# Scheduling of the embedding's ScalarE share between the attention steps

A Trainium2 kernel in raw Bass, reviewed for correctness before it was run.

## The reference

~~~python
import numpy as np
import jax
import jax.numpy as jnp
def _softmax(x, axis=-1):
    return jax.nn.softmax(x, axis=axis)
def _gelu(x):
    return jax.nn.gelu(x, approximate=True)
def _silu(x):
    return jax.nn.silu(x)
def _sigmoid(x):
    return jax.nn.sigmoid(x)
def _layernorm(x, axis=-1, eps=1e-05):
    m = jnp.mean(x, axis=axis, keepdims=True)
    v = jnp.var(x, axis=axis, keepdims=True)
    return (x - m) / jnp.sqrt(v + eps)
def _scatter_add(tgt, idx, src, axis=0):
    return tgt.at[idx].add(src)
def _segment_sum(src, seg, n):
    return jax.ops.segment_sum(src, seg, n)
kernel_name = 'mk_early_fusion_d1_tok_img1024_r4_fcc297'
def setup_inputs(seed: int=0):
    np.random.seed(seed)
    _w = jnp.asarray
    def _rec_inputs():
        import jax
        import jax.numpy as jnp
        _rk = jax.random.key(seed)
        x = -0.00016672 + 0.999947 * jax.random.normal(jax.random.fold_in(_rk, 1), (32, 96, 96, 3), jnp.float32)
        txt = -3.39011e-05 + 0.925824 * jax.random.normal(jax.random.fold_in(_rk, 2), (32, 77, 256), jnp.float32)
        return (x, txt)
    x, txt = _rec_inputs()
    def _L0_tok_setup():
        import jax, jax.numpy as jnp
        import numpy as np
        B, H, W_IMG, C = (64, 96, 96, 3)
        P1, P2 = (16, 16)
        DIM_OUT = 256
        DIM_PATCH = P1 * P2 * C
        def patchify(x, p1, p2):
            bb, s1, s2, d = x.shape
            n1, n2 = (s1 // p1, s2 // p2)
            x = x.reshape(bb, n1, p1, n2, p2, d)
            x = x.transpose(0, 1, 3, 2, 4, 5)
            return (x.reshape(bb, n1 * n2, p1 * p2 * d), [n1, n2])
        key = jax.random.key(seed)
        k1, k2 = jax.random.split(key)
        x = jax.random.normal(k1, (B, H, W_IMG, C), dtype=jnp.float32)
        limit = float(np.sqrt(6.0 / (DIM_PATCH + DIM_OUT)))
        W = jax.random.uniform(k2, (DIM_OUT, DIM_PATCH), dtype=jnp.float32, minval=-limit, maxval=limit)
        b = jnp.zeros((DIM_OUT,), dtype=jnp.float32)
        return {'x': x, 'W': W, 'b': b}
    _L0_tok_all = _L0_tok_setup()
    _L0_tok_in = {k: v for k, v in _L0_tok_all.items() if k in ('W', 'b')}
    del _L0_tok_all
    def _L0_attn_setup():
        import jax, jax.numpy as jnp
        import numpy as np
        B, T, C, NH = (32, 128, 256, 16)
        DH = C // NH
        def _rope_tables(seq_len, dim):
            inv = 1.0 / 10000.0 ** (np.arange(0, dim, 2, dtype=np.float32) / dim)
            freqs = np.arange(seq_len, dtype=np.float32)[:, None] * inv[None, :]
            return (jnp.asarray(np.cos(freqs)), jnp.asarray(np.sin(freqs)))
        def _apply_rope(x, cos, sin):
            b, t, h, d = x.shape
            d2 = d // 2
            xv = x.reshape(b, t, h, d2, 2)
            x0, x1 = (xv[..., 0], xv[..., 1])
            c = cos[None, :t, None, :]
            s = sin[None, :t, None, :]
            o0 = x0 * c - x1 * s
            o1 = x0 * s + x1 * c
            return jnp.stack([o0, o1], axis=-1).reshape(b, t, h, d)
        key = jax.random.key(seed)
        ks = jax.random.split(key, 5)
        scale = 0.02
        return {'x': jax.random.normal(ks[0], (B, T, C), dtype=jnp.float32), 'Wq': jax.random.normal(ks[1], (C, C), dtype=jnp.float32) * scale, 'Wk': jax.random.normal(ks[2], (C, C), dtype=jnp.float32) * scale, 'Wv': jax.random.normal(ks[3], (C, C), dtype=jnp.float32) * scale, 'Wo': jax.random.normal(ks[4], (C, C), dtype=jnp.float32) * scale}
    _L0_attn_all = _L0_attn_setup()
    _L0_attn_in = {k: v for k, v in _L0_attn_all.items() if k in ('Wq', 'Wk', 'Wv', 'Wo')}
    del _L0_attn_all
    def _L0_ffn_setup():
        import jax, jax.numpy as jnp
        import numpy as np
        T, Z, D_DIM = (8, 512, 256)
        N_EXP, P_SLOT, H = (64, 32, 256)
        LN_EPS = 1e-05
        key = jax.random.key(seed)
        k = jax.random.split(key, 5)
        s = 0.02
        return {'x': jax.random.normal(k[0], (T, Z, D_DIM), dtype=jnp.float32), 'phi_w': jax.random.normal(k[1], (N_EXP * P_SLOT, D_DIM), dtype=jnp.float32) * s, 'phi_b': jax.random.normal(k[2], (N_EXP * P_SLOT,), dtype=jnp.float32) * s, 'expert_w': jax.random.normal(k[3], (N_EXP, D_DIM, H), dtype=jnp.float32) * s, 'expert_b': jax.random.normal(k[4], (N_EXP, H), dtype=jnp.float32) * s}
    _L0_ffn_all = _L0_ffn_setup()
    _L0_ffn_in = {k: v for k, v in _L0_ffn_all.items() if k in ('phi_w', 'phi_b', 'expert_w', 'expert_b')}
    del _L0_ffn_all
    return {'x': x, 'txt': txt, 'L0_tok_W': _L0_tok_in['W'], 'L0_tok_b': _L0_tok_in['b'], 'L0_attn_Wq': _L0_attn_in['Wq'], 'L0_attn_Wk': _L0_attn_in['Wk'], 'L0_attn_Wv': _L0_attn_in['Wv'], 'L0_attn_Wo': _L0_attn_in['Wo'], 'L0_ffn_phi_w': _L0_ffn_in['phi_w'], 'L0_ffn_phi_b': _L0_ffn_in['phi_b'], 'L0_ffn_expert_w': _L0_ffn_in['expert_w'], 'L0_ffn_expert_b': _L0_ffn_in['expert_b']}
def reference(x, txt, L0_tok_W, L0_tok_b, L0_attn_Wq, L0_attn_Wk, L0_attn_Wv, L0_attn_Wo, L0_ffn_phi_w, L0_ffn_phi_b, L0_ffn_expert_w, L0_ffn_expert_b):
    import jax
    import jax.numpy as jnp
    def _L0_tok_ref(x, W, b):
        import jax, jax.numpy as jnp
        import numpy as np
        B, H, W_IMG, C = (64, 96, 96, 3)
        P1, P2 = (16, 16)
        DIM_OUT = 256
        DIM_PATCH = P1 * P2 * C
        def patchify(x, p1, p2):
            bb, s1, s2, d = x.shape
            n1, n2 = (s1 // p1, s2 // p2)
            x = x.reshape(bb, n1, p1, n2, p2, d)
            x = x.transpose(0, 1, 3, 2, 4, 5)
            return (x.reshape(bb, n1 * n2, p1 * p2 * d), [n1, n2])
        patches, n_list = patchify(x, P1, P2)
        out = jnp.einsum('bnk,ok->bno', patches, W) + b
        return out
    def _L0_attn_ref(x, Wq, Wk, Wv, Wo):
        import jax, jax.numpy as jnp
        import numpy as np
        B, T, C, NH = (32, 128, 256, 16)
        DH = C // NH
        def _rope_tables(seq_len, dim):
            inv = 1.0 / 10000.0 ** (np.arange(0, dim, 2, dtype=np.float32) / dim)
            freqs = np.arange(seq_len, dtype=np.float32)[:, None] * inv[None, :]
            return (jnp.asarray(np.cos(freqs)), jnp.asarray(np.sin(freqs)))
        def _apply_rope(x, cos, sin):
            b, t, h, d = x.shape
            d2 = d // 2
            xv = x.reshape(b, t, h, d2, 2)
            x0, x1 = (xv[..., 0], xv[..., 1])
            c = cos[None, :t, None, :]
            s = sin[None, :t, None, :]
            o0 = x0 * c - x1 * s
            o1 = x0 * s + x1 * c
            return jnp.stack([o0, o1], axis=-1).reshape(b, t, h, d)
        b, t, c = x.shape
        cos, sin = _rope_tables(t, DH)
        q = (x @ Wq.T).reshape(b, t, NH, DH)
        k = (x @ Wk.T).reshape(b, t, NH, DH)
        v = (x @ Wv.T).reshape(b, t, NH, DH)
        q = _apply_rope(q, cos, sin)
        k = _apply_rope(k, cos, sin)
        q = q.transpose(0, 2, 1, 3)
        k = k.transpose(0, 2, 1, 3)
        v = v.transpose(0, 2, 1, 3)
        att = jnp.einsum('bhqd,bhkd->bhqk', q.astype(jnp.float32), k.astype(jnp.float32))
        att = att * DH ** (-0.5)
        att = jax.nn.softmax(att, axis=-1).astype(v.dtype)
        out = jnp.einsum('bhqk,bhkd->bhqd', att, v)
        out = out.transpose(0, 2, 1, 3).reshape(b, t, c)
        return out @ Wo.T
    def _L0_ffn_ref(x, phi_w, phi_b, expert_w, expert_b):
        import jax, jax.numpy as jnp
        import numpy as np
        T, Z, D_DIM = (8, 512, 256)
        N_EXP, P_SLOT, H = (64, 32, 256)
        LN_EPS = 1e-05
        t, z, d = x.shape
        n = expert_w.shape[0]
        p = phi_w.shape[0] // n
        logits = (jnp.einsum('tzd,ed->tze', x, phi_w) + phi_b).reshape(t, z, n, p)
        D = jax.nn.softmax(logits, axis=3)
        C = jax.nn.softmax(logits, axis=2)
        X_tilde = jnp.einsum('tznp,tzd->npd', D, x)
        X_tilde = jnp.clip(X_tilde, -33000.0, 65000.0)
        mu = jnp.mean(X_tilde, axis=-1, keepdims=True)
        var = jnp.mean(jnp.square(X_tilde - mu), axis=-1, keepdims=True)
        X_tilde = (X_tilde - mu) * jax.lax.rsqrt(var + LN_EPS)
        X_tilde = jnp.tanh(X_tilde)
        Y_tilde = jnp.einsum('npd,ndH->npH', X_tilde, expert_w) + expert_b[:, None, :]
        Y = jnp.einsum('tznp,npH->tzH', C, Y_tilde)
        return Y
    h = _L0_tok_ref(x, L0_tok_W, L0_tok_b)
    h = jnp.concatenate([h, txt], axis=1)
    h = h + _L0_attn_ref(_layernorm(h, axis=-1), L0_attn_Wq, L0_attn_Wk, L0_attn_Wv, L0_attn_Wo)
    h = h + _L0_ffn_ref(_layernorm(h, axis=-1), L0_ffn_phi_w, L0_ffn_phi_b, L0_ffn_expert_w, L0_ffn_expert_b)
    return h
_drawn_inputs = setup_inputs
def setup_inputs(seed=0):
    import zlib
    import numpy as np
    out = dict(_drawn_inputs(seed))
    spreads = {'L0_tok_b': (0.0, 0.1)}
    factors = {'L0_attn_Wq': 8.0, 'L0_attn_Wk': 8.0, 'L0_ffn_phi_b': 31.073}
    for name, (base, spread) in spreads.items():
        noise = np.random.default_rng([zlib.crc32(name.encode()), seed]).standard_normal(out[name].shape)
        drawn = base * np.exp(spread * noise) if base else spread * noise
        out[name] = jnp.asarray(drawn.astype(out[name].dtype))
    for name, factor in factors.items():
        out[name] = (out[name] * factor).astype(out[name].dtype)
    return out
~~~

## The kernel before

This version passed the check below.

Parts that the change does not touch are left out, as marked.

~~~python
import numpy as np
import concourse.bass as bass
from concourse import mybir
from contextlib import ExitStack
F32 = mybir.dt.float32
F32R = mybir.dt.float32r
ALU = mybir.AluOpType
ACT = mybir.ActivationFunctionType
AX_X = mybir.AxisListType.X
BATCH, PATCHES, WORDS, C = 32, 36, 77, 256
T = PATCHES + WORDS
TOKENS = BATCH * T
PDIM = 16 * 16 * 3
KP = PDIM // 128
KC = C // 128
HEADS, DH = 16, 16
EXPERTS, SLOTS = 64, 32
E = EXPERTS * SLOTS
EB = E // 128
EPB = 128 // SLOTS
EPS = 1e-5
CLIP_LO, CLIP_HI = -33000.0, 65000.0
GH = 4
GROUPS = HEADS // GH
FULL_TILES = TOKENS // 128
SHORT = TOKENS - FULL_TILES * 128
TILES = FULL_TILES + 1
COMBINE_RING = 4
TG = 4
# ... lines 30 to 44 left out
def embed(nc, ctx, lasting, patches, wt, bias_row, emb, loads, identity, ident):
    tiles = BATCH * PATCHES // 128
    BANKS = 4
    turn = {-4: range(0, 1), -3: range(1, 3), -2: range(3, 6), -1: range(6, tiles), 0: range(0)}
    sb = lambda name, shape, dt=F32: ctx.enter_context(nc.sbuf_tensor(f"embed_{name}", shape, dt, side="right"))
    sem = lambda name: lasting.enter_context(nc.semaphore(f"embed_{name}"))
# ... lines 51 to 55 left out
    with ExitStack() as banks:
        acc = [banks.enter_context(nc.psum_tensor(f"embed_acc{i}", [128, 512], F32)) for i in range(BANKS)]
# ... lines 58 to 135 left out
def attend(nc, ctx, lasting, embedded, emb_out, begun, ident_in, first_tile, emb, txt, rope_cos, rope_sin, identity, ident, wqk, wv, wo, phi, slot_bias, phi_parts, h2):
    e_sync, e_vector, e_gpsimd, e_scalar, e_tensor = embedded
    emb_sb, emb_ready = first_tile
    (wqk_hi, wqk_lo), (wv_hi, wv_lo), (wo_hi, wo_lo) = wqk, wv, wo
    sb = lambda name, shape, dt=F32: ctx.enter_context(nc.sbuf_tensor(f"attend_{name}", shape, dt))
    pb = lambda name, shape: ctx.enter_context(nc.psum_tensor(f"attend_{name}", shape, F32))
    sem = lambda name: lasting.enter_context(nc.semaphore(f"attend_{name}"))
# ... lines 143 to 167 left out
    PIECES = 4
# ... lines 169 to 179 left out
    HALF = GROUPS // 2
# ... lines 181 to 197 left out
    def wait_for(eng, which, n):
        if not isinstance(n, int) or n > 0:
            eng.wait_ge(which, val(n))
    def steps(eng, step, enter, follow, last=BATCH + 2):
        def straight(b):
            step(b, lambda n: (b + n) // 2, b % 2, [0 <= b + n < BATCH for n in (3, 2, 1, 0, -1, -2)])
# ... lines 204 to 210 left out
        for b in range(BATCH - 3, last):
            straight(b)
            follow(eng, b)
    def sync(sp, follow):
        def load(dst, ld, b, par):
            sp.dma_start(dst[par][0:PATCHES, :], emb[bass.ds(val(b * PATCHES), PATCHES), :]).then_inc(ld[par], 16)
# ... lines 217 to 229 left out
            if b == -1:
                sp.dma_start(phi_drop[:], phi[0:1, 1].broadcast_to([128, E])).then_inc(phi_in, 16)
                sp.dma_start(phi_raw[:, 0], phi[:, 0]).then_inc(phi_in, 16)
                sp.dma_start(phi_raw[0:112, 1], phi[1:113, 1]).then_inc(phi_in, 16)
                sp.dma_start(phi_raw[112:127, 1], phi[113:128, 1]).then_inc(phi_in, 16)
                sp.dma_start(phi_raw[127:128, 1], slot_bias).then_inc(phi_in, 16)
            if b <= 0:
                e_sync(sp, b)
            if b == -3:
                sp.wait_ge(emb_out[0], 16)
            if b == -2:
                sp.wait_ge(emb_out[1], 16)
            if b == 0:
                sp.wait_ge(emb_out[2], 16 * (BATCH * PATCHES // 128 - 2))
            step(b, None, b % 2, [0 <= b + n < BATCH for n in (3, 2, 1, 0, -1, -2)])
        with sp.Fori(0, (BATCH - 8) // 2) as k:
            for c in (3, 4):
                step(Count(k, 2, c), None, c % 2, [True] * 6)
        for b in range(BATCH - 5, BATCH + 2):
            step(b, None, b % 2, [0 <= b + n < BATCH for n in (3, 2, 1, 0, -1, -2)])
            follow(sp, b)
    def vector(dve, follow, rest):
        e_vector(dve, -5)
        nc.vector.memset(eps[:], EPS)
        nc.vector.memset(power[:], -0.5).then_inc(consts, 1)
        for i in range(2):
            nc.vector.memset(vp[i][:], 0.0).then_inc(values_clear, 1)
        dve.wait_ge(values_clear, 2)
        for i in range(2):
            nc.vector.memset(vp[i][:, :, DH:DH + 1], 1.0).then_inc(pads_ok, 1)
        def finish(b):
            dve.wait_ge(o_ps_ok, val(b))
            nc.vector.reciprocal(rz[:], o_ps[:, :, :, DH]).then_inc(rz_ok, 1)
            dve.wait_ge(rz_ok, val(b))
            wait_for(dve, ont_ps_ok, b - 1)
            nc.vector.tensor_tensor(on[:], o_ps[:, :, :, 0:DH],
                                    rz[:].unsqueeze(3).broadcast_to([T, GROUPS, GH, DH]),
                                    ALU.mult).then_inc(on_ok, 1)
        def add(b, half, par, turns):
            dve.wait_ge(wo_ok, val(b - 1))
            dve.wait_ge(v_ok, val(b + 2) if turns else BATCH)
            dve.wait_ge(hr_ld[par], val(32 * (half(-2) + 1)))
            if not isinstance(b, int) or b >= 4:
                dve.wait_ge(h2_out[par], val(16 * half(-2)))
            nc.vector.tensor_tensor(h_out[par][:], wo_ps, h_res[par][:], ALU.add).then_inc(h2_ok, 1)
        def low(b, normalises):
            dve.wait_ge(ont_hi_ok, val(b))
            dve.wait_ge(xt_hi_ok, val(b + 4) if normalises else BATCH)
            nc.vector.tensor_tensor(ont_lo[:], ont_ps, ont_hi[:].bitcast(F32), ALU.subtract).then_inc(ont_lo_ok, 1)
        def step(b, half, par, flags):
            normalises, projects, turns, scores, finishes, adds = flags
            if scores:
                dve.wait_ge(score_ok, val(b + 1))
                nc.vector.tensor_reduce(maxima[:, :, DH:DH + GROUPS],
                                        p_score[:, :, 0:GROUPS * T].rearrange("p j (g t) -> p j g t", t=T),
                                        AX_X, ALU.max, negate=True).then_inc(max_ok, 1)
            if finishes:
                finish(b)
            if scores:
                dve.wait_ge(qmax_ps_ok, val(b + 1))
                dve.wait_ge(q_ok, val(b + 1))
                wait_for(dve, shifted_ok, b)
                nc.vector.tensor_tensor(qmax[:], qt[par][:], p_q[:, 0, 0:T].unsqueeze(1).broadcast_to([128, GROUPS, T]),
                                        ALU.add).then_inc(qmax_ok, 1)
            if adds:
                add(b, half, par, turns)
            if normalises:
                dve.wait_ge(h_ld[1 - par], val(32 * (half(3) + 1)))
                nc.vector.bn_stats(stats[:], h_in[1 - par][:]).then_inc(stats_ok, 1)
                dve.drain()
                nc.vector.bn_aggr(mv[:], stats[:]).then_inc(mv_ok, 1)
                dve.wait_ge(rstd_ok, val(b + 4))
                wait_for(dve, xt_ps_ok, b + 2)
                nc.vector.tensor_scalar(xn[1 - par][:], h_in[1 - par][:], mv[:, 0:1], rstd[:], ALU.subtract,
                                        ALU.mult).then_inc(xn_ok, 1)
            if isinstance(b, int) and b < 0:
                e_vector(dve, b)
            if projects:
                dve.wait_ge(tables_in, 32)
                dve.wait_ge(qk_ok, val(b + 3))
                wait_for(dve, stack_ok, 4 * (b + 2))
                qk3 = p_qk[:].rearrange("p (h d) -> p h d", d=DH)
                nc.vector.tensor_tensor(rope_a[:], qk3, cos[:].unsqueeze(1).broadcast_to([T, 2 * HEADS, DH]),
                                        ALU.mult)
                for e in range(2):
                    last = nc.vector.tensor_tensor(
                        rope_b[:].rearrange("p h (i e) -> p h i e", e=2)[:, :, :, e],
                        qk3.rearrange("p h (i e) -> p h i e", e=2)[:, :, :, 1 - e],
                        sin[:].rearrange("p (i e) -> p i e", e=2)[:, :, e].unsqueeze(1).broadcast_to(
                            [T, 2 * HEADS, DH // 2]), ALU.mult)
                last.then_inc(rope_ok, 1)
            if finishes:
                low(b, normalises)
            if normalises:
                dve.wait_ge(xt_hi_ok, val(b + 4))
                nc.vector.tensor_tensor(xt_lo[1 - par][:], xt_ps, xt_hi[1 - par][:].bitcast(F32),
                                        ALU.subtract).then_inc(xt_lo_ok, 1)
        dve.wait_ge(stack_clear, 3 + 2 * GROUPS)
        def first_rows(acc, bias):
            nc.vector.tensor_tensor(h_in[0][0:PATCHES, :], acc[0:PATCHES, 0:C], bias[0:PATCHES], ALU.add).then_inc(h_ld[0], 16)
        e_vector(dve, -4, first_rows)
        steps(dve, step, lambda dve, b: b == 0 and e_vector(dve, b), follow, BATCH)
        rest(lambda: finish(BATCH), lambda b: add(b + 2, lambda n: (b + 2 + n) // 2, b % 2, False), lambda: low(BATCH, False))
    def gpsimd(pool, follow):
        for i in range(2):
            nc.gpsimd.memset(stack[i][:], 0.0).then_inc(stack_clear, 1)
        pool.wait_ge(stack_clear, 2)
        for i in range(2):
            for g in range(GROUPS):
                nc.gpsimd.memset(stack[i][:, 1, GH * g:GH * (g + 1), DH + g:DH + g + 1], 1.0).then_inc(stack_clear, 1)
        nc.gpsimd.memset(maxima[:], 0.0).then_inc(stack_clear, 1)
        pool.wait_ge(consts, 1)
        pool.wait_ge(stack_clear, 3 + 2 * GROUPS)
        def step(b, half, par, flags):
            normalises, projects, turns, scores, finishes, adds = flags
            if normalises:
                pool.wait_ge(mv_ok, val(b + 4))
                nc.gpsimd.tensor_tensor(mv[:, 1:2], mv[:, 1:2], eps[:], ALU.add).then_inc(var_ok, 1)
                pool.wait_ge(var_ok, val(b + 4))
                nc.gpsimd.tensor_tensor(rstd[:], mv[:, 1:2], power[:], ALU.pow).then_inc(rstd_ok, 1)
            if projects:
                pool.wait_ge(rope_ok, val(b + 3))
                if scores:
                    pool.wait_ge(k_ps_ok, val(b + 1))
                by_parity = lambda t, s: t[:, HEADS * s:HEADS * (s + 1)].rearrange("p (a j e) d -> p a j e d", j=GH, e=2)
                for s in range(2):
                    for e in range(2):
                        dst = stack[par][:, s].rearrange("p (a e j) r -> p a e j r", e=2, j=GH)[:, :, e, :, 0:DH]
                        nc.gpsimd.tensor_tensor(dst, by_parity(rope_a, s)[:, :, :, e], by_parity(rope_b, s)[:, :, :, e],
                                                ALU.add).then_inc(stack_ok, 1)
            if isinstance(b, int) and 0 <= b < PIECES:
                pool.wait_ge(phi_in, 80)
                i = b
                rows = slice(0, 128 if i < PIECES // KC else 127)
                part = slice(i * KC * E // PIECES % E, i * KC * E // PIECES % E + KC * E // PIECES)
                nc.gpsimd.tensor_tensor(piece(phi_raw, i)[rows], piece(phi_raw, i)[rows], phi_drop[rows, part],
                                        ALU.subtract).then_inc(phi_sub_ok, 1)
            if isinstance(b, int) and 1 <= b <= PIECES:
                i = b - 1
                pool.wait_ge(phi_hi_ok, i + 1)
                nc.gpsimd.tensor_tensor(piece(phi_lo, i), piece(phi_raw, i), piece(phi_hi, i).bitcast(F32),
                                        ALU.subtract).then_inc(phi_lo_ok, 1)
        e_gpsimd(pool, -4)
        steps(pool, step, e_gpsimd, follow)
    def scalar(act, follow, rest):
        act.wait_ge(begun, 16)
        act.dma_start(ident[:], identity).then_inc(ident_in, 16)
        for b in range(2):
            act.dma_start(h_in[b][PATCHES:T, :], txt[b * WORDS:(b + 1) * WORDS, :]).then_inc(h_ld[b], 16)
        act.dma_start(cos[:], rope_cos).then_inc(tables_in, 16)
        act.dma_start(sin[:], rope_sin).then_inc(tables_in, 16)
        act.wait_ge(pads_ok, 2)
        def exp_half(b, i):
            act.wait_ge(shifted_ok, val(b + 1))
            wait_for(act, pv_ok, b)
            part = slice(HALF * i, HALF * (i + 1))
            nc.scalar.activation(prob_t[:, :, part, :], p_score[:, :, HALF * T * i:HALF * T * (i + 1)].rearrange(
                "p j (g t) -> p j g t", t=T), ACT.Exp, scale=DH ** -0.5).then_inc(exp_ok, 1)
        def keep_values(b):
            act.wait_ge(pv_ok, val(b))
            wait_for(act, o_ps_ok, b - 1)
            nc.scalar.activation(ot_sb[:], ot_ps, ACT.Copy).then_inc(ot_ok, 1)
        def high(b, normalises):
            act.wait_ge(ont_ps_ok, val(b))
            act.wait_ge(xt_ps_ok, val(b + 4) if normalises else BATCH)
            wait_for(act, wo_ok, b - 1)
            nc.scalar.activation(ont_hi[:], ont_ps, ACT.Copy).then_inc(ont_hi_ok, 1)
        def step(b, half, par, flags):
            normalises, projects, turns, scores, finishes, adds = flags
            if finishes:
                keep_values(b)
            if turns:
                act.wait_ge(q_ps_ok, val(b + 2))
                wait_for(act, score_ok, b)
                nc.scalar.activation(qt[1 - par][:], p_q[:, :, 0:T], ACT.Copy).then_inc(q_ok, 1)
                act.wait_ge(v_ps_ok, val(b + 2))
                wait_for(act, wo_ok, b - 1)
                wait_for(act, pv_ok, b)
                nc.scalar.activation(vp[1 - par][:, :, 0:DH], v_ps.rearrange("p (h d) -> p h d", d=DH),
                                     ACT.Copy).then_inc(v_ok, 1)
            if turns:
                act.wait_ge(k_ps_ok, val(b + 2))
                wait_for(act, shifted_ok, b)
                nc.scalar.activation(kt[1 - par][:], p_k[:, :, 0:T], ACT.Copy).then_inc(k_ok, 1)
            if scores:
                exp_half(b, 0)
                exp_half(b, 1)
            if finishes:
                high(b, normalises)
            if normalises:
                act.wait_ge(xt_ps_ok, val(b + 4))
                wait_for(act, v_ps_ok, b + 2)
                nc.scalar.activation(xt_hi[1 - par][:], xt_ps, ACT.Copy).then_inc(xt_hi_ok, 1)
            if isinstance(b, int) and 1 <= b <= PIECES:
                i = b - 1
                act.wait_ge(phi_sub_ok, i + 1)
                nc.scalar.activation(piece(phi_hi, i), piece(phi_raw, i), ACT.Copy).then_inc(phi_hi_ok, 1)
        act.wait_ge(emb_ready, 1)
        act.dma_start(h_in[1][0:PATCHES, :], emb_sb[PATCHES:2 * PATCHES, 0]).then_inc(h_ld[1], 16)
        e_scalar(act, -4)
        steps(act, step, e_scalar, follow, BATCH)
        rest(lambda: keep_values(BATCH), lambda: high(BATCH, False))
    def tensor(pe, follow, ahead, rest):
        pe.wait_ge(pads_ok, 2)
        def score(par):
            for g in range(GROUPS):
                for j in range(GH):
                    rows = slice(32 * j, 32 * j + DH)
                    last = nc.tensor.matmul(p_score[:, j, g * T:(g + 1) * T], qt[par][rows, g, :], kt[par][rows, g, :],
                                            start=True, stop=True)
            last.then_inc(score_ok, 1)
        def shifted_score(par):
            for g in range(GROUPS):
                for j in range(GH):
                    rows = slice(32 * j, 32 * j + DH + GROUPS)
                    last = nc.tensor.matmul(p_score[:, j, g * T:(g + 1) * T], kt[par][rows, g, :], qmax[rows, g, :],
                                            start=True, stop=True)
            last.then_inc(shifted_ok, 1)
        def turn_stack(out, par, s, done):
            for g in range(GROUPS):
                last = nc.tensor.transpose(out[:, g, 0:T], stack[par][:, s, GH * g:GH * (g + 1), :], ident[0:T, 0:T])
            last.then_inc(done, 1)
        def weigh_values(par, g):
            for j in range(GH):
                last = nc.tensor.matmul(ot_ps[32 * j:32 * j + 32, g, :], vp[par][:, head_of(g, j), :],
                                        prob_t[:, j, g, :], start=True, stop=True)
            return last
        def split_product(out, hi, lo, w_hi, w_lo, terms=range(3)):
            for n in terms:
                a, w = ((hi, w_hi), (hi, w_lo), (lo, w_hi))[n]
                for k in range(KC):
                    last = nc.tensor.matmul(out, a[:, k, :], w[:, k, :], start=n == 0 and k == 0,
                                            stop=n == 2 and k == KC - 1)
            return last
        def turn_values(b, turns):
            pe.wait_ge(ot_ok, val(b))
            pe.wait_ge(rope_ok, val(b + 2) if turns else BATCH)
            for g in range(GROUPS):
                last = nc.tensor.transpose(p_qk[:, 128 * g:128 * g + 128], ot_sb[:, g, :], ident[:, :])
            last.then_inc(o_ps_ok, 1)
        def project_out(b):
            pe.wait_ge(ont_lo_ok, val(b - 1))
            split_product(wo_ps, ont_hi, ont_lo, wo_hi, wo_lo).then_inc(wo_ok, 1)
        def turn_back(b, turns):
            pe.wait_ge(on_ok, val(b))
            wait_for(pe, h2_ok, b - 1)
            pe.wait_ge(v_ok, val(b + 2) if turns else BATCH)
            for k in range(KC):
                last = nc.tensor.transpose(ont_ps[:, k, :], on[:].rearrange("p g j d -> p (g j d)")[:, 128 * k:128 * k + 128],
                                           ident[0:T, 0:T])
            last.then_inc(ont_ps_ok, 1)
        def step(b, half, par, flags):
            normalises, projects, turns, scores, finishes, adds = flags
            if scores:
                pe.wait_ge(q_ok, val(b + 1))
                pe.wait_ge(k_ok, val(b + 1))
                wait_for(pe, exp_ok, 2 * b)
                score(par)
            if finishes:
                turn_values(b, turns)
            if turns:
                pe.wait_ge(stack_ok, val(4 * (b + 2) - 2))
                wait_for(pe, qmax_ok, b)
                turn_stack(p_q, 1 - par, 0, q_ps_ok)
                pe.wait_ge(xt_lo_ok, val(b + 3) if projects else BATCH)
                wait_for(pe, ont_lo_ok, b - 1)
                split_product(v_ps, xt_hi[1 - par], xt_lo[1 - par], wv_hi, wv_lo).then_inc(v_ps_ok, 1)
            if adds:
                project_out(b)
            if scores:
                pe.wait_ge(max_ok, val(b + 1))
                pe.wait_ge(q_ok, val(b + 2) if turns else BATCH)
                nc.tensor.transpose(p_q[:, 0, 0:T], maxima[:], ident[0:T, 0:T]).then_inc(qmax_ps_ok, 1)
            if turns:
                pe.wait_ge(stack_ok, val(4 * (b + 2)))
                wait_for(pe, ot_ok, b)
                turn_stack(p_k, 1 - par, 1, k_ps_ok)
            if projects:
                pe.wait_ge(xt_lo_ok, val(b + 3))
                if finishes:
                    pe.wait_ge(on_ok, val(b))
                else:
                    wait_for(pe, rope_ok, b + 2)
                split_product(p_qk[:], xt_hi[par], xt_lo[par], wqk_hi, wqk_lo, (0,))
            if scores:
                pe.wait_ge(qmax_ok, val(b + 1))
                shifted_score(par)
            if projects:
                split_product(p_qk[:], xt_hi[par], xt_lo[par], wqk_hi, wqk_lo, (1, 2)).then_inc(qk_ok, 1)
            if finishes:
                turn_back(b, turns)
            if isinstance(b, int) and b == BATCH - 1:
                ahead()
            if normalises:
                pe.wait_ge(xn_ok, val(b + 4))
                wait_for(pe, h2_ok, b - 1)
                wait_for(pe, v_ok, b + 2)
                for k in range(KC):
                    last = nc.tensor.transpose(xt_ps[:, k, :], xn[1 - par][:, 128 * k:128 * k + 128], ident[0:T, 0:T])
                last.then_inc(xt_ps_ok, 1)
            if scores:
                if turns:
                    pe.wait_ge(k_ok, val(b + 2))
                pe.wait_ge(v_ok, val(b + 1))
                for g in range(GROUPS):
                    pe.wait_ge(exp_ok, val(2 * b + g // HALF + 1))
                    last = weigh_values(par, g)
                last.then_inc(pv_ok, 1)
        e_tensor(pe, -4)
        steps(pe, step, e_tensor, follow, BATCH)
        rest(lambda: turn_values(BATCH, False), lambda b: project_out(b + 2), lambda: turn_back(BATCH, False))
    return (sync, vector, gpsimd, scalar, tensor), (phi_lo_ok, PIECES), (qmax_ok, h2_ok, h2_out), phi_raw
def slots(nc, ctx, h2, phi, phi_raw, ident, ct_dram, ebias, wexp, w_slots, out, weights_split, attended):
    phi_hi, phi_lo = phi
    phi_lo_ok, pieces = weights_split
    qmax_ok, h2_ok, h2_out = attended
    sb = lambda name, shape, dt=F32: ctx.enter_context(nc.sbuf_tensor(f"slots_{name}", shape, dt))
    pb = lambda name, shape: ctx.enter_context(nc.psum_tensor(f"slots_{name}", shape, F32))
    sem = lambda name: ctx.enter_context(nc.semaphore(f"slots_{name}"))
    RING = 2 * TG
    NB = 4
    XB = EXPERTS // NB
    UNITS = EB // 2
    PER = UNITS // TG
    CT_STORES = 2 * EPB
    LAST = TILES - 1
    bank = lambda c: slice(c * XB, (c + 1) * XB)
    shalf = lambda i: slice(i * SLOTS // 2, (i + 1) * SLOTS // 2)
    nhalf = lambda i: slice(i * EXPERTS // 2, (i + 1) * EXPERTS // 2)
    with ExitStack() as sums:
        sums_bias = sums.enter_context(nc.sbuf_tensor("sums_bias", [128, EB, 2, C], F32))
    xacc, eb = sums_bias[:, :, 0], sums_bias[:, :, 1]
    y_parts = sb("y_parts", [128, EB, 2, C], F32R)
    y_hi, y_lo = y_parts[:, :, 0], y_parts[:, :, 1]
    behind = [sb(f"disp{i}", [128, EXPERTS, SLOTS]) for i in range(TG + 1, RING)]
    with ExitStack() as first:
        group = [first.enter_context(nc.sbuf_tensor(f"slots_disp{i}", [128, EXPERTS, SLOTS], F32)) for i in range(TG, 0, -1)]
    hi, lo = [[sb(f"{part}{i}", [128, EB, 128], F32R) for i in range(2)] for part in ("hi", "lo")]
    ct = [sb(f"ct{i}", [128, EB, 128]) for i in range(2)]
    disp = [sb("disp0", [128, EXPERTS, SLOTS]), *group[::-1], *behind]
    h_t = [sb(f"h_t{i}", [128, C]) for i in range(2)]
    xn = [sb(f"xn{i}", [128, C + 1]) for i in range(2)]
    x = [sb(f"x{i}", [128, C]) for i in range(RING)]
    stats, mv, rstd, power = sb("stats", [128, 6]), sb("mv", [128, 2]), sb("rstd", [128, 1]), sb("power", [128, 1])
    eps = sb("eps", [128, 1])
    xt_hi, xt_lo = sb("xt_hi", [128, KC, 128], F32R), sb("xt_lo", [128, KC, 128], F32R)
    short_x = sb("short_x", [128, KC, SHORT])
    dmax, cmax = sb("dmax", [128, EXPERTS]), sb("cmax", [128, SLOTS])
    dsum, csum = sb("dsum", [128, 2, EXPERTS]), sb("csum", [128, 2, SLOTS])
    comb = [sb(f"comb{i}", [128, SLOTS, EXPERTS]) for i in range(2)]
    e_stats, e_mv, e_rstd = sb("e_stats", [128, EB, 6]), sb("e_mv", [128, EB, 2]), sb("e_rstd", [128, EB])
    e_power = sb("e_power", [128, EB])
    part_sum = [sb(f"part_sum{i}", [128, 2, C]) for i in range(2)]
    logits = pb("logits", [128, EXPERTS, SLOTS])
    p_turn = [pb(f"p_turn{i}", [128, 4, 128]) for i in range(2)]
    p_sum = [pb(f"p_sum{i}", [128, 2, C]) for i in range(2)]
    w = w_slots + [disp[i][:].rearrange("p n s -> p (n s)").rearrange("p (j k c) -> p j k c", j=EPB, k=KC)
                   for i in (5, 6, 7, 0)]
    WRING = len(w)
    xst = [t[:, 0:C].rearrange("p (k c) -> p k c", k=KC) for t in xn]
    y = [t[:] for t in h_t]
    flat = logits[:].rearrange("p n s -> p (n s)")
    p_t = [flat[:, 512 * i:512 * i + 256].rearrange("p (k c) -> p k c", k=KC) for i in range(2)]
    p_y = [flat[:, 512 * (2 + i):512 * (2 + i) + C] for i in range(2)]
    as_weights = lambda t: t.rearrange("p (b c) -> p b c", c=128)
    raw = ([as_weights(comb[i][:].rearrange("p s n -> p (s n)")) for i in (1, 0)] + [ct[i][:] for i in (1, 0)])
    h_res = [x[i] for i in (5, 6, 7, 0)]
    o = [sb(f"o{i}", [128, C]) for i in range(2)]
    p_o = [p_turn[i][:].rearrange("p b c -> p (b c)") for i in range(2)]
    QUARTERS = 128 // SHORT
    short_disp, short_comb = disp[0][:, 0:EXPERTS // QUARTERS, :], comb[0][:, 0:SLOTS // QUARTERS, :]
    short_in = sem("short_in")
    consts = sem("consts")
    h_ld, ct_st = [sem("h_ld0"), sem("h_ld1")], [sem("ct_st0"), sem("ct_st1")]
    stats_ok, mv_ok, var_ok, rstd_ok, x_ok = sem("stats_ok"), sem("mv_ok"), sem("var_ok"), sem("rstd_ok"), sem("x_ok")
    xt_ps_ok, xt_hi_ok, xt_lo_ok = sem("xt_ps_ok"), sem("xt_hi_ok"), sem("xt_lo_ok")
    logit_ok, dmax_ok, dsub_ok, cmax_ok, csub_ok = sem("logit_ok"), sem("dmax_ok"), sem("dsub_ok"), sem("cmax_ok"), sem("csub_ok")
    dexp_ok, cexp_ok, dsum_ok, csum_ok = sem("dexp_ok"), sem("cexp_ok"), sem("dsum_ok"), sem("csum_ok")
    drec_ok, crec_ok, disp_ok, comb_ok = sem("drec_ok"), sem("crec_ok"), sem("disp_ok"), sem("comb_ok")
    kept_ok, copied_ok = sem("kept_ok"), sem("copied_ok")
    ct_ps_ok, ct_ok, sum_ok, acc_ok = sem("ct_ps_ok"), sem("ct_ok"), sem("sum_ok"), sem("acc_ok")
    add_ok, last_ok = sem("add_ok"), sem("last_ok")
    eb_in, w_in = sem("eb_in"), [sem(f"w_in{i}") for i in range(WRING)]
    clip_ok, e_stats_ok, e_mv_ok, e_var_ok, e_rstd_ok = sem("clip_ok"), sem("e_stats_ok"), sem("e_mv_ok"), sem("e_var_ok"), sem("e_rstd_ok")
    norm_ok, tanh_ok, t_ps_ok, t_ok = sem("norm_ok"), sem("tanh_ok"), sem("t_ps_ok"), sem("t_ok")
    y_ps_ok, y_ok, y_hi_ok, y_lo_ok = sem("y_ps_ok"), sem("y_ok"), sem("y_hi_ok"), sem("y_lo_ok")
    w_ld, res_ld = [sem(f"w_ld{i}") for i in range(COMBINE_RING)], [sem(f"res_ld{i}") for i in range(COMBINE_RING)]
    hi_ok, lo_ok, mm_ok, half_ok, o_ok = sem("hi_ok"), sem("lo_ok"), sem("mm_ok"), sem("half_ok"), sem("o_ok")
    st = [sem("st0"), sem("st1")]
    static = lambda t: isinstance(t, int)
    rows_of = lambda t: SHORT if static(t) and t == 0 else 128
    first_row = lambda t: 0 if static(t) and t == 0 else t * 128 - (128 - SHORT)
    def wait_for(eng, which, n):
        if not static(n) or n > 0:
            eng.wait_ge(which, val(n))
    def steps(eng, step, first=1):
        for t in range(first, TG + 1):
            step(t, lambda n: (t + n) // 2, t)
        with eng.Fori(0, (LAST - TG) // RING - 1) as k:
            for c in range(TG + 1, TG + 1 + RING):
                step(Count(k, RING, c), lambda n, c=c: Count(k, TG, (c + n) // 2), c)
# ... lines 631 to 655 left out
    FINAL = PER * LAST
    def sync(sp, attend):
# ... lines 658 to 684 left out
        def step(t, half, c):
# ... lines 686 to 697 left out
            if not static(t) or t >= 1:
                store(t - 1, (c + 1) % 2)
        def follow(sp, b):
            lead(sp, b, BATCH - 5, begin)
            if BATCH - 1 <= b <= BATCH:
                step(b - BATCH, lambda n: (b - BATCH + n) // 2, b - BATCH)
        attend(sp, follow)
        for i in range(2):
            sp.wait_ge(h2_out[i], 16 * (BATCH // 2))
        for j in range(EPB):
            sp.dma_start(eb[SLOTS * j:SLOTS * (j + 1)], ebias[j:j + 1].broadcast_to([SLOTS, EB, C])).then_inc(eb_in, 16)
        steps(sp, step)
        load_weights(0, 0, 128)
        store(LAST, LAST % 2)
# ... lines 712 to 730 left out
    def vector(dve, attend):
# ... lines 732 to 787 left out
        def step(t, half, c, after=(lambda: None, lambda: None)):
# ... lines 789 to 818 left out
            for s, u in sums(t, c) if own_sums(t) else []:
                keep_sum(s, u)
        def follow(dve, b):
            lead(dve, b, BATCH - 3, begin)
            if b == BATCH - 3:
# ... lines 824 to 830 left out
        def rest(finish, add, low):
# ... lines 832 to 849 left out
            step(1, lambda n: (1 + n) // 2, 1, (low, lambda: add(BATCH - 1)))
        attend(dve, follow, rest)
        steps(dve, step, 2)
        combine_sum(LAST, LAST, 128)
        def gather(u):
# ... lines 855 to 910 left out
    def gpsimd(pool, attend):
# ... lines 912 to 919 left out
        def step(t, half, c):
# ... lines 921 to 951 left out
            elif live:
# ... lines 953 to 966 left out
                nc.gpsimd.tensor_tensor(m, m, csum[0:rows, 1].unsqueeze(2).broadcast_to([rows, SLOTS, EXPERTS]),
                                        ALU.mult).then_inc(comb_ok, 1)
        def follow(pool, b):
            lead(pool, b, BATCH - 3, begin)
            t = b - BATCH + 1
            if b < BATCH:
                step(t, lambda n: (t + n) // 2, t)
        attend(pool, follow)
        steps(pool, step)
        def deviation(u):
            part = slice(2 * u, 2 * u + 2)
# ... lines 978 to 998 left out
    def scalar(act, attend):
# ... lines 1000 to 1086 left out
        attend(act, lambda eng, b: lead(eng, b, BATCH - 3, lambda: None), rest)
        steps(act, step)
        def tanh(u):
            act.wait_ge(norm_ok, 2 * u + 2)
# ... lines 1091 to 1129 left out
    def tensor(pe, attend):
# ... lines 1131 to 1240 left out
        pe.wait_ge(h2_ok, BATCH)
        steps(pe, step)
        def products(u):
            pe.wait_ge(disp_ok, TILES - 1)
# ... lines 1245 to 1306 left out
def program(nc, patches, txt, wt, tok_b, wqk, wv, wo, phi, phi_b, wexp, ebias, rope_cos, rope_sin, identity, out):
    emb = nc.dram_tensor("emb", (BATCH * PATCHES, C), F32, kind="Internal").ap()
    h2 = nc.dram_tensor("h2", (TOKENS, C), F32, kind="Internal").ap()
    ct = nc.dram_tensor("combine_t", (TILES * 128, EB, 128), F32, kind="Internal").ap()
    def parts(ctx, name, shape):
        return [ctx.enter_context(nc.sbuf_tensor(f"{name}_{part}", shape, F32R)) for part in ("hi", "lo")]
    with (nc.sbuf_tensor("ident", [128, 128], F32) as ident, ExitStack() as whole):
        with ExitStack() as shared:
            phi_parts = parts(shared, "phi", [128, KC, E])
        w_slots = [whole.enter_context(nc.sbuf_tensor(f"expert_w{i}", [128, EPB, KC, C], F32))[:] for i in range(2 * KC)]
# ... lines 1317 to 1344 left out
def kernel(x, txt, L0_tok_W, L0_tok_b, L0_attn_Wq, L0_attn_Wk, L0_attn_Wv, L0_attn_Wo, L0_ffn_phi_w, L0_ffn_phi_b,
# ... lines 1346 to 1371 left out
    args = {n: nc.dram_tensor(n, v.shape, mybir.dt.from_np(v.dtype), kind="ExternalInput").ap() for n, v in arrays.items()}
    out = nc.dram_tensor("out", (TOKENS, C), F32, kind="ExternalOutput").ap()
# ... lines 1374 to 1377 left out
~~~

## The change

The patch embedding is interleaved with the first attention steps, and each engine receives its share through a per-step callback. This version has ScalarE take its embedding share for step `b - 1` when it enters step `b`. The aim is to keep embedding waits off the front of ScalarE's attention work. The other four engines keep their schedule.

~~~diff
--- before.py
+++ after.py
@@ -426,9 +426,9 @@
                 nc.scalar.activation(piece(phi_hi, i), piece(phi_raw, i), ACT.Copy).then_inc(phi_hi_ok, 1)
         act.wait_ge(emb_ready, 1)
         act.dma_start(h_in[1][0:PATCHES, :], emb_sb[PATCHES:2 * PATCHES, 0]).then_inc(h_ld[1], 16)
         e_scalar(act, -4)
-        steps(act, step, e_scalar, follow, BATCH)
+        steps(act, step, lambda act, b: e_scalar(act, b - 1), follow, BATCH)
         rest(lambda: keep_values(BATCH), lambda: high(BATCH, False))
     def tensor(pe, follow, ahead, rest):
         pe.wait_ge(pads_ok, 2)
         def score(par):
~~~

## The check

The check is the build for the chip, then a run in the instruction-level simulator with its race detector on. The run must end, and the outputs must be finite and agree with the reference within bounds. The ways it can end:

A. it passes
B. a data race: two accesses to the same memory (SBUF, PSUM or DRAM) that nothing orders, a PSUM bank conflict among them
C. a semaphore race: a wait that different increments can meet, or an increment or clear that is not ordered with a wait and can change what the wait sees
D. deadlock or hang: instructions wait on each other for ever, whether the build finds the cycle, the simulator stops, or the run times out
E. NaN or inf turns up in an output or on the way
F. wrong values: finite, but they differ from the reference by more than the check allows
G. a read of memory that was never written or still holds another tile's data, or an access out of bounds
H. the build refuses the kernel: no space, an operand or instruction that the hardware rules do not allow, or a check of the builder such as low-precision accumulation
I. the chip stops the program with an error

## The review, before the run

**Sequence of calls.** The body of `embed` and the first half of `steps` are not shown. What is shown fixes most of the order.
- `turn` has keys -4 to 0, holding tiles {0}, {1,2}, {3,4,5}, {6,7,8} and nothing.
- The first attention step is b = -3, because `normalises` means `0 <= b + 3`.
- `sync` calls `e_sync` only for `b <= 0`, and `vector` passes `b == 0 and e_vector(dve, b)` as its callback. `enter` therefore most likely runs for -3, -2, -1 and 0.

Before the change ScalarE ran `e_scalar` at -4 (the explicit call), then -3, -2, -1, 0. After it, the explicit `e_scalar(act, -4)` is still there and the callback gives -4, -3, -2, -1. So the -4 share runs twice and the 0 share never runs. The 0 share is probably empty, since `turn[0]` is `range(0)`.

**The repeated share (least trusted place).** Between the two -4 calls ScalarE has no attention work. Whatever share -4 writes is written again at once, while its consumers have already been released.

`act.wait_ge(emb_ready, 1)` stands before the explicit call. So share -4 cannot be an input to tile 0's own product. Two readings remain.

1. It stores tile 0 from `emb_sb` to `emb`.
   - The second DMA overwrites `emb` rows 0..127.
   - At b = -3 SyncE waits for `emb_out[0]` to reach 16, then loads from `emb`. By the tile boundaries this is batch 2, rows 72..107.
   - Nothing orders that read with the second store, nor the two stores with each other. The Trainium skill's page "DMA: Bandwidth & Descriptors" says that sharing a queue does not order two DMAs.
   - `emb_out[0]` would reach 32 against a wait of 16, so increments of either store could satisfy it. That is a weaker semaphore finding.
2. It makes a rounded copy or an evacuation for a later product, as `phi_hi` does.
   - The second write of that buffer meets PE, VectorE or GpSimd reading it after the first increment.
   - A guard for ring reuse would not stop it, because the index is the same early tile.
   - The completion count is then ahead by one share, so later consumers may start too soon.

This code orders even same-engine overwrites explicitly. `dve.wait_ge(values_clear, 2)` stands between two memsets of `vp`. An unguarded rewrite is therefore unlikely to be tolerated.

**Lateness and deadlock.** Share -3 now follows ScalarE's step -3. That step blocks at `act.wait_ge(xt_ps_ok, val(b + 4))`, a count of 1.
- `xt_ps_ok` comes from PE step -3, after `e_tensor(-3)`.
- PE needs `xn_ok`, which needs `rstd_ok` from GpSimd step -3, after `e_gpsimd(-3)`.
- If `e_tensor(-3)` or `e_gpsimd(-3)` waits for ScalarE's share -3, a cycle closes. The repeated share adds increments for only one tile where two are due.
- If the shares are stores, or work one turn ahead, no cycle closes. SyncE's wait of `16 * (BATCH * PATCCHES // 128 - 2)`, 16 * 7 = 112, at b = 0 would still be met by shares issued on ScalarE's entry to 0. ScalarE's step -1 does not need that SyncE step.

So deadlock is the serious alternative. The duplicate write would still come earlier in ScalarE's stream than any such stall.

**Checked and unaffected.**
- The attention counts on ScalarE (`q_ok`, `v_ok`, `k_ok`, `exp_ok`, `xt_hi_ok`) are incremented only in `step`, which is unchanged.
- `h_ld[1]` still gets 16 from the text load and 16 from the `emb_sb` copy before the first shifted call.
- The `phi_hi` pieces for b = 1..4 are outside the changed calls.
- `follow` and the slots phase still receive `b`, not `b - 1`.
- No shape, dtype, allocation or activation function changes, so a build refusal is unlikely.
- Repeating a store or copy writes equal bytes, so wrong values would need a premature consumer first.

A pass would require share -4 to be empty or safe to repeat, and `turn[-4] = range(0, 1)` argues against that.

Chances: A 4%, B 49%, C 9%, D 29%, E 1%, F 3%, G 3%, H 1%, I 1%.

Forecast: B.

## The result

The version failed with a data race.

~~~text
RaceCondition: Single-core race (core 0)
WRITE(emb) without proper synchronization with prior op WRITE(emb) that updates embed_emb_out0 to 16, but this WRITE only waited on embed_emb_out0 >= 0. Both are SDMA packets (numbered per (queue, engine) ring, over the whole run, in the order their producers registered them): prior is packets on HWDGE queue of Activation (qActDynamicHW) engines 0,1,2,3,4,5,6,7,8,9,10,11,12,13,14,15 (#6 on engine 0); current is packets on HWDGE queue of Activation (qActDynamicHW) engines 0,1,2,3,4,5,6,7,8,9,10,11,12,13,14,15 (#7 on engine 0): same ring (engine 0), but no packet from #6 up to (not including) #7 [cut]
Prior Instruction I-3315 : ACT DMACopy wait:S[embed_emb_ready]>=1 out=[dt.float32@emb_set:[[256, 128], [1, 256]]] in=[dt.float32@embed_emb_sb_set:[[2304, 128], [1, 256]]] queue=qActDynamicHW mode=Copy oob_is_err=True cce_op=AluOpType.bypass single_packet=False ant_dge_precooked=True  update:S[embed_emb_out0]+=16
Current Instruction I-3317 : ACT DMACopy wait:S[embed_emb_ready]>=1 out=[dt.float32@emb_set:[[256, 128], [1, 256]]] in=[dt.float32@embed_emb_sb_set:[[2304, 128], [1, 256]]] queue=qActDynamicHW mode=Copy oob_is_err=True cce_op=AluOpType.bypass single_packet=False ant_dge_precooked=True  update:S[embed_emb_out0]+=16
~~~

## The repair

A later version passed the same check. Against the failing version:

~~~diff
--- before.py
+++ after.py
@@ -421,19 +421,19 @@
                 wait_for(act, v_ps_ok, b + 2)
                 nc.scalar.activation(xt_hi[1 - par][:], xt_ps, ACT.Copy).then_inc(xt_hi_ok, 1)
             if isinstance(b, int) and 1 <= b <= PIECES:
                 i = b - 1
                 act.wait_ge(phi_sub_ok, i + 1)
                 nc.scalar.activation(piece(phi_hi, i), piece(phi_raw, i), ACT.Copy).then_inc(phi_hi_ok, 1)
         act.wait_ge(emb_ready, 1)
         act.dma_start(h_in[1][0:PATCHES, :], emb_sb[PATCHES:2 * PATCHES, 0]).then_inc(h_ld[1], 16)
         e_scalar(act, -4)
-        steps(act, step, lambda act, b: e_scalar(act, b - 1), follow, BATCH)
+        steps(act, step, lambda act, b: b == -2 and e_scalar(act, -3), follow, BATCH)
         rest(lambda: keep_values(BATCH), lambda: high(BATCH, False))
     def tensor(pe, follow, ahead, rest):
         pe.wait_ge(pads_ok, 2)
         def score(par):
             for g in range(GROUPS):
                 for j in range(GH):
                     rows = slice(32 * j, 32 * j + DH)
                     last = nc.tensor.matmul(p_score[:, j, g * T:(g + 1) * T], qt[par][rows, g, :], kt[par][rows, g, :],
                                             start=True, stop=True)
~~~

## Why

**The fault.** Two lines of the failing version call the same ScalarE share. The explicit `e_scalar(act, -4)` stands just before `steps(...)`. The changed callback is `lambda act, b: e_scalar(act, b - 1)`. At the first attention step, b = -3, it evaluates to `e_scalar(act, -4)`. The head of `steps`, which calls the callback, is left out. A second copy of the same store in the tool's report fits this reading, as does the repair, which removes that call and passes.

**From the code to the message.**
- I-3315 and I-3317 are both Activation `DMACopy` instructions. Each moves 128 rows of 256 floats from `emb_sb` to `emb`, waits for `embed_emb_ready` to reach 1, and adds 16 to `embed_emb_out0`. `turn` gives step -4 the single tile `range(0, 1)`, so this is the store of tile 0, issued twice.
- `emb_ready` is already met when the first store goes out. The second store's only wait is therefore satisfied at once, and it does not wait for `emb_out0` to reach 16. That is what "only waited on embed_emb_out0 >= 0" says.
- Both stores use the same Activation queue and engines 0 to 15. The Trainium skill's page "DMA: Bandwidth & Descriptors" states that this does not order their writes. The detector reports write against write on `emb`.

There is a second consequence, which the tool did not report. `emb_out0` would rise to 32 in total, while SyncE at b = -3 waits with `sp.wait_ge(emb_out[0], 16)`. That wait was written for one store.

**The repair.** One line changes: the callback becomes `lambda act, b: b == -2 and e_scalar(act, -3)`. At b = -3 it now does nothing, so share -4 runs only through the explicit call. Tile 0 is stored once, and `emb_out0` ends at the 16 that SyncE expects. This is a cure: the second write is gone, and nothing was merely hidden from the checker.

The other effects of that line do not bear on the race:
- Share -3 still runs at b = -2, as the failing version's callback would have it (-2 - 1 = -3). The delay of that share is kept, and the repaired run passes, so that delay was neither the fault nor a deadlock.
- The callbacks for -2 and -1, which the failing version would have made at b = -1 and b = 0, are dropped. The repaired run passes without them, so ScalarE's calls there do no work that the result needs. That includes SyncE's wait at b = 0 for 16 * 7 = 112 on `emb_out[2]`, which must be met by other stores.

A smaller change would keep the failing callback and guard only b = -3, for example `b > -3 and e_scalar(act, b - 1)` (not run). Deleting the explicit call instead would also leave one store (not run).

**Not settled.** The body of `e_scalar` is left out, so what its share -3 contains is unknown, as is whether shares -2 and -1 are empty. Whether the failing version would have shown another fault after this report is also open.

## On a chip

Yes, it could do harm: the two stores carry the same bytes as long as `emb_sb` is unchanged, but both add to one semaphore, and the DMA skill page reports that with two DMAs in flight on one semaphore a wait can be met by the second's engine increments before all of the first's data has landed. SyncE's wait for 16 on `emb_out[0]` could then pass early, and its load from `emb` could pick up old rows. This rests on that page and on the wait in the code; no chip run is shown.

## The review in hindsight

The review was right, and for the right reason. The deciding step was evaluating the callback at its first value: "So the -4 share runs twice and the 0 share never runs." From there its first reading, that the share stores tile 0 from `emb_sb` to `emb`, matched the report, including "nor the two stores with each other". Its count of 32 against a wait of 16 follows from the two increments of 16 in the message, though the tool did not report that wait.

It kept 29% on deadlock through the later run of share -3. The repaired version keeps that delay at b = -2 and passes, so that doubt did not hold. The lines that could have closed it earlier are among those left out. The second reading, a rewritten compute buffer, was not what the tool reported, but nothing printed before the result excluded it.

## What to carry to other kernels

When a per-step callback is shifted by one, list its argument for every call and add any explicit call made before the loop: a prologue call plus a shifted callback can run one share twice. A repeated store of equal bytes can still be a race, since one issuing queue does not order the writes of two DMAs: check what orders the second store after the first one's completion, and what orders it with the readers of those bytes. Also compare the semaphore's new total with the waits on it, because extra increments can release a consumer early.
